# A change to a kernel

A Trainium2 kernel in raw Bass. Each change is traced through the code before it is run; then its result is given, and at the end why.

## The inputs

From the reference program:

~~~python
kernel_name = 'mk_dlrm_tower_d1_rec_r8_1eb9c9'
~~~

The reference program's inputs, by name, type and shape:

~~~text
dense_ctx: float32 [1024, 16]
ids: int32 [1024, 39]
tbl_0: float32 [125000, 16]
tbl_1: float32 [1000, 16]
tbl_2: float32 [1000, 16]
tbl_3: float32 [125000, 16]
tbl_4: float32 [1000, 16]
tbl_5: float32 [125000, 16]
tbl_6: float32 [12500, 16]
tbl_7: float32 [1250, 16]
tbl_8: float32 [1250, 16]
tbl_9: float32 [125000, 16]
tbl_10: float32 [1000, 16]
tbl_11: float32 [1000, 16]
tbl_12: float32 [12500, 16]
tbl_13: float32 [12500, 16]
tbl_14: float32 [12500, 16]
tbl_15: float32 [1000, 16]
tbl_16: float32 [1250, 16]
tbl_17: float32 [125000, 16]
tbl_18: float32 [1000, 16]
tbl_19: float32 [1000, 16]
tbl_20: float32 [125000, 16]
tbl_21: float32 [1000, 16]
tbl_22: float32 [125000, 16]
tbl_23: float32 [1000, 16]
tbl_24: float32 [125000, 16]
tbl_25: float32 [125000, 16]
tbl_26: float32 [12500, 16]
tbl_27: float32 [1000, 16]
tbl_28: float32 [1000, 16]
tbl_29: float32 [125000, 16]
tbl_30: float32 [1000, 16]
tbl_31: float32 [12500, 16]
tbl_32: float32 [1250, 16]
tbl_33: float32 [12500, 16]
tbl_34: float32 [125000, 16]
tbl_35: float32 [12500, 16]
tbl_36: float32 [12500, 16]
tbl_37: float32 [125000, 16]
tbl_38: float32 [125000, 16]
W_top1: float32 [272, 512]
b_top1: float32 [512]
W_top2: float32 [512, 256]
b_top2: float32 [256]
W_top3: float32 [256, 1]
L0_rec_w0: float32 [39, 39, 128]
L0_rec_w1: float32 [39, 64, 128]
L0_rec_w2: float32 [39, 64, 128]
L0_rec_b0: float32 [128]
L0_rec_b1: float32 [128]
L0_rec_b2: float32 [128]
~~~

## The kernel

This version passes the check below.

~~~python
import concourse.bass as bass
from concourse import mybir
FP32 = mybir.dt.float32
FP32R = mybir.dt.float32r
I32 = mybir.dt.int32
ALU = mybir.AluOpType
ACT = mybir.ActivationFunctionType
AX = mybir.AxisListType
B, F, D, S = 1024, 39, 16, 128
HALF = S // 2
CHUNK = 128
CHUNKS = B // CHUNK
QS = 4
SB = CHUNK // QS
N = SB * D
STEPS = CHUNKS * QS
SHIFTS = (F + 1) // 2
SLOTS = S // F
ROWS0 = SLOTS * F
TILES0 = -(-SHIFTS // SLOTS)
LAST0 = (SHIFTS - SLOTS * (TILES0 - 1)) * F
TILES = (F + 1) // 2
LASTT = (F - 2 * (TILES - 1)) * HALF
GT = 2
GROUPS = [(a, a + GT) for a in (*range(0, TILES - 2 * GT, GT), TILES - GT, TILES - 2 * GT)]
NG = len(GROUPS)
TAIL = NG - 2
SPLIT = {1: (0, 2, 3, 5, 6, TAIL), 2: (2, 4, 5, 6, TAIL)}
TWICE = {1: (0, 2, 4, 6), 2: (2, 4, 6)}
POOL_LOWS = {1: (3,), 2: (5,)}
POOL_GROUPS = [(0, 4), (4, TILES0)]
G_FIRST = 2 * NG
G_STEP = 2 * NG
K_FIRST = 2 * len(SPLIT[1])
K_STEP = len(SPLIT[1]) + len(SPLIT[2])
GATHERS = (14, 0, 12, 13)
STORE_AT = 4
POOL0_AT = (5, 9)
PAIRS = (0, 6, 12, TILES)
RELU0_AFTER = 5
RELU2_AFTER = 4
TR_AT = 1
SUM2_AT = 9
SUM01_AT = 6
RING = 8
HRING = 4
J1, J2, DENSE = 512, 256, 16
MN = 512
def rows_of(layer, tile):
    if layer == 0:
        return LAST0 if tile == TILES0 - 1 else ROWS0
    return LASTT if tile == TILES - 1 else S
def is_split(layer, t):
    if layer == 0:
        return False
    g = next(g for g, (a, b) in enumerate(GROUPS) if a <= t < b)
    return g in SPLIT[layer] and (g != TAIL or t == TILES - 1)
def tile_at(layer, t):
    before = [(l, x) for l in range(3) for x in range(TILES if l else TILES0)]
    before = before[:before.index((layer, t))]
    return sum(is_split(*x) == is_split(layer, t) for x in before)
def build(nc, dense, ids, tables, wa, wb, w1, w2, biases, wt1, bt1, wt2, bt2, wt3, ident, out):
    def sb(name, shape, dt=FP32):
        return nc.alloc_sbuf_tensor(name, shape, dt)
    sem = nc.alloc_semaphore
    x0_dram = nc.dram_tensor("x0_scratch", [STEPS, 2 * F, N], FP32).ap()
    ids_all = sb("ids_all", [CHUNK, CHUNKS, F], I32)
    ids_now = sb("ids_now", [CHUNK, F], I32)
    emb = sb("emb", [CHUNK, F * D])
    x0t = sb("x0t", [F, QS, D, SB])
    eye = sb("eye", [128, 128])
    x0_rep = sb("x0_rep", [ROWS0, N])
    x0_shift = sb("x0_shift", [ROWS0, TILES0, N])
    x0_pair = sb("x0_pair", [S, 2, TILES, N])
    direct01 = sb("direct01", [S, 2, N])
    direct2 = sb("direct2", [S, N])
    logit01 = sb("logit01", [S, B])
    logit2 = sb("logit2", [S, B])
    prod_ptr = nc.sbuf_base
    prod = sb("prod", [S, RING, GT, N])
    low = nc.alloc_sbuf_tensor_at("low", [S, RING, GT, N], FP32R, offset=prod_ptr)
    high = sb("high", [S, HRING, GT, N], FP32R)
    kinds = [is_split(l, t) for l in range(3) for t in range(TILES if l else TILES0)]
    n32, nsp = kinds.count(False), kinds.count(True)
    w_32 = sb("w_32", [S, n32, S])
    w_hi = sb("w_hi", [S, nsp, S], FP32R)
    w_lo = sb("w_lo", [S, nsp, S], FP32R)
    bias = sb("bias", [S, 3])
    bias_t1 = sb("bias_t1", [128, J1 // 128])
    bias_t2 = sb("bias_t2", [128, J2 // 128])
    w_t3 = sb("w_t3", [128, J2 // 128])
    stage = prod[:, :, :, :].rearrange("p r g n -> p (r g n)").rearrange("p (t s) -> p t s", s=S)
    STAGE = {0: 0, 1: 2 * TILES0, 2: 2 * TILES0 + TILES}
    even = x0_pair[:, 0, :, :].rearrange("p t n -> p (t n)")
    odd = x0_pair[:, 1, :, :].rearrange("p t n -> p (t n)")
    w_t1 = even[:, 0:3 * J1].rearrange("p (k j) -> p k j", k=3)
    w_t2 = even[:, 3 * J1:3 * J1 + 4 * J2].rearrange("p (k j) -> p k j", k=4)
    dense_t = even[0:DENSE, 3 * J1 + 4 * J2:3 * J1 + 4 * J2 + B]
    y_row = even[0:1, 3 * J1 + 4 * J2 + B:3 * J1 + 4 * J2 + 2 * B]
    dense_in = even[:, 3 * J1 + 4 * J2 + 2 * B:3 * J1 + 4 * J2 + 2 * B + CHUNKS * DENSE].rearrange(
        "p (c f) -> p c f", f=DENSE)
    h1 = odd[:, 0:4 * B].rearrange("p (m b) -> p m b", m=4)
    h2 = odd[:, 4 * B:6 * B].rearrange("p (m b) -> p m b", m=2)
    z_ps = {l: nc.alloc_psum_tensor(f"z{l}_ps", [S, N], FP32) for l in range(3)}
    tr_ps = [nc.alloc_psum_tensor(f"tr{i}_ps", [S, N], FP32) for i in range(2)]
    x_dup = {l: nc.alloc_psum_tensor(f"x{l}_dup", [S, N], FP32) for l in (1, 2)}
    mlp_ps = list(z_ps.values())
    MR = len(mlp_ps)
    s_ids, s_idsc, s_eye, s_dense = sem("ids_loaded"), sem("ids_copied"), sem("eye_loaded"), sem("dense_loaded")
    s_w, s_bias, s_wz = sem("weights_loaded"), sem("biases_loaded"), sem("weights_zeroed")
    s_xz = sem("x0_pads_zeroed")
    s_ws, s_wp = sem("weights_summed"), sem("weights_ready")
    s_emb = sem("emb_gathered")
    s_tr, s_trc, s_scr = sem("transposed"), sem("transposes_copied"), sem("x0_stored")
    s_shift = sem("shifts_loaded")
    s_pair = [[sem(f"pairs_loaded_{p}_{part}") for part in range(len(PAIRS) - 1)] for p in ("even", "odd")]
    s_prod0, s_used0 = sem("layer0_products_ready"), sem("layer0_products_used")
    s_prod, s_used = sem("products_ready"), sem("products_used")
    s_hi, s_lo, s_lo_pool = sem("high_ready"), sem("low_ready_dve"), sem("low_ready_pool")
    s_z = {l: sem(f"z{l}_ready") for l in range(3)}
    s_x = {1: sem("x1_ready"), 2: sem("x2_ready")}
    s_d = {l: sem(f"direct{l}_ready") for l in range(3)}
    s_sum01, s_sum2 = sem("direct01_summed"), sem("direct2_summed")
    s_wt = sem("mlp_weights_loaded")
    s_dtr, s_dtc = sem("dense_transposed"), sem("dense_copied")
    s_m, s_mr = sem("mlp_product_ready"), sem("mlp_relu_done")
    s_out = sem("y_stored")
    s_pe_note, s_pool_note = sem("transposes_begun"), sem("gathers_begun")
    s_sp_note = sem("chunk_loads_begun")
    def layers_of(c, q):
        if c is None:
            return (0, 1)
        return (2,) if q >= QS - 2 and isinstance(c, int) and c == CHUNKS - 1 else (0, 2, 1)
    def number(c, q, layer, n):
        if c is None:
            return n[1] * q
        total = 2 * n[1] + (n[1] + n[2]) * q + (n[1] + n[2]) * QS * c
        if isinstance(c, int) and c == CHUNKS - 1 and q == QS - 1:
            return total - n[1]
        return total + n[2] if layer == 1 else total
    def start_of(c, q, layer):
        return number(c, q, layer, {1: NG, 2: NG}), number(c, q, layer, {l: len(SPLIT[l]) for l in (1, 2)})
    def lows_ready(c, q, layer, g):
        by_pool = g in POOL_LOWS[layer]
        same = {l: [x for x in SPLIT[l] if (x in POOL_LOWS[l]) == by_pool] for l in (1, 2)}
        return (s_lo_pool if by_pool else s_lo,
                number(c, q, layer, {l: len(same[l]) for l in (1, 2)}) + same[layer].index(g) + 1)
    def step_of(c, q, layer):
        return q if c is None else QS * c + (q + (0 if layer == 2 else 2))
    def slot_of(c, q, layer):
        return start_of(c if c is None or layers_of(c, q) == (2,) else 0, q, layer)
    block = nc.Block()
    with block:
        @block.sync
        def _(sp):
            sp.dma_start(ids_all[:, :, :], ids.rearrange("(c p) f -> p c f", p=CHUNK)).then_inc(s_ids, 16)
            sp.dma_start(eye[:, :], ident).then_inc(s_eye, 16)
            sp.wait_ge(s_wz, 1)
            full = ROWS0 * (TILES0 - 1)
            sp.dma_start(stage[0:ROWS0, 0:TILES0 - 1, :],
                         wa[0:full, :].rearrange("(t p) s -> p t s", p=ROWS0)).then_inc(s_w, 16)
            sp.dma_start(stage[0:LAST0, TILES0 - 1, :], wa[full:full + LAST0, :]).then_inc(s_w, 16)
            sp.dma_start(stage[F:ROWS0, TILES0, :], wb[F:ROWS0, :]).then_inc(s_w, 16)
            sp.dma_start(stage[0:ROWS0, TILES0 + 1:2 * TILES0 - 1, :],
                         wb[ROWS0:full, :].rearrange("(t p) s -> p t s", p=ROWS0)).then_inc(s_w, 16)
            sp.dma_start(stage[0:LAST0, 2 * TILES0 - 1, :], wb[full:full + LAST0, :]).then_inc(s_w, 16)
            for l, w in ((1, w1), (2, w2)):
                flat = w.rearrange("h k s -> (h k) s")
                n = S * (TILES - 1)
                sp.dma_start(stage[:, STAGE[l]:STAGE[l] + TILES - 1, :],
                             flat[0:n, :].rearrange("(t p) s -> p t s", p=S)).then_inc(s_w, 16)
                sp.dma_start(stage[0:LASTT, STAGE[l] + TILES - 1, :], flat[n:n + LASTT, :]).then_inc(s_w, 16)
            def row(i, r):
                return x0_dram[i, r, :]
            def load_shifts(i):
                for j in range(SLOTS):
                    tiles = len(range(j, SHIFTS, SLOTS))
                    at = row(i, j)
                    sp.dma_start(x0_shift[j * F:(j + 1) * F, 0:tiles, :],
                                 bass.AP(at.tensor, at.offset, [[N, F], [SLOTS * N, tiles], [1, N]])).then_inc(s_shift, 16)
                    sp.dma_start(x0_rep[j * F:(j + 1) * F, :], x0_dram[i, 0:F, :]).then_inc(s_shift, 16)
            def load_pairs(i, parity):
                for part, (t0, t1) in enumerate(zip(PAIRS, PAIRS[1:])):
                    if not (isinstance(i, int) and i < 2):
                        sp.wait_ge(s_prod, G_STEP * i + (G_FIRST - 2 * G_STEP + (NG if t1 == TILES else t1 // GT)))
                    for j in range(2):
                        tiles = len(range(2 * t0 + j, min(2 * t1, F), 2))
                        at = row(i, 2 * t0 + j)
                        sp.dma_start(x0_pair[j * HALF:(j + 1) * HALF, parity, t0:t0 + tiles, :],
                                     bass.AP(at.tensor, at.offset, [[0, HALF], [2 * N, tiles], [1, N]])
                                     ).then_inc(s_pair[parity][part], 16)
            def chunk(c):
                sp.wait_ge(s_scr, 32 * (c + 1))
                sp.sem_inc(s_sp_note, 1)
                for q in range(QS):
                    i = QS * c + q
                    if not (isinstance(c, int) and i == 0):
                        sp.wait_ge(s_used0, i)
                    load_shifts(i)
                    load_pairs(i, q % 2)
            sp.wait_ge(s_xz, 1)
            chunk(0)
            with sp.Fori(1, CHUNKS) as c:
                chunk(c)
            sp.wait_ge(s_prod, start_of(CHUNKS - 1, QS - 2, 2)[0] + NG)
            sp.dma_start(dense_in, dense.rearrange("(c p) f -> p c f", p=CHUNK)).then_inc(s_dense, 16)
            sp.dma_start(w_t1[:, 0:2, :], wt1[0:2 * S, :].rearrange("(k p) j -> p k j", p=S)).then_inc(s_wt, 16)
            sp.dma_start(w_t1[0:DENSE, 2, :], wt1[2 * S:2 * S + DENSE, :]).then_inc(s_wt, 16)
            sp.dma_start(w_t2, wt2.rearrange("(k p) j -> p k j", p=128)).then_inc(s_wt, 16)
            sp.wait_ge(s_mr, 2 * 4 + 2 * 2 + 2)
            sp.dma_start(out.rearrange("b o -> o b"), y_row[:, :]).then_inc(s_out, 16)
            sp.wait_ge(s_out, 16)
        @block.gpsimd
        def _(pool):
            pool.wait_ge(s_ids, 16)
            def indices(c):
                nc.gpsimd.tensor_copy(ids_now[:, :], ids_all[:, c, :]).then_inc(s_idsc, 1)
                pool.wait_ge(s_idsc, c + 1)
                pool.sem_inc(s_pool_note, 1)
            def gather(f0, f1):
                for f in range(f0, f1):
                    pool.indirect_dma_start(emb[:, f * D:(f + 1) * D], None, tables[f][:, :],
                                            bass.IndirectOffsetOnAxis(ap=ids_now[:, f:f + 1], axis=0)).then_inc(s_emb, 16)
            def store(c):
                pool.wait_ge(s_trc, QS * (c + 1))
                for half in range(2):
                    dst = x0_dram[bass.ds(QS * c, QS), half * F:(half + 1) * F, :]
                    pool.dma_start(dst.rearrange("q f n -> f q n"),
                                   x0t[:, :, :, :].rearrange("f q d b -> f q (d b)")).then_inc(s_scr, 16)
            def products0(step, part):
                if part == 0:
                    pool.wait_ge(s_shift, 2 * SLOTS * 16 * (step + 1))
                a, b = POOL_GROUPS[part]
                nc.gpsimd.tensor_tensor(x0_shift[:, a:b, :], x0_shift[:, a:b, :],
                                        x0_rep[:, :].unsqueeze(1).to_broadcast([ROWS0, b - a, N]),
                                        ALU.mult).then_inc(s_prod0, 1)
            def low_parts(l, g, c, q):
                sg, sk = slot_of(c, q, l)
                k = SPLIT[l].index(g)
                slot = (sg + g) % RING
                pool.wait_ge(s_hi, start_of(c, q, l)[1] + k + 1)
                nc.gpsimd.tensor_tensor(low[:, slot, :, :], prod[:, slot, :, :],
                                        high[:, (sk + k) % HRING, :, :].bitcast(FP32), ALU.subtract).then_inc(s_lo_pool, 1)
            def body(c, q, f0, f1, next_step=None):
                slots = [(l, g) for l in layers_of(c, q) if l for g in range(NG)]
                for n, (l, g) in enumerate(slots):
                    if g in POOL_LOWS[l]:
                        low_parts(l, g, c, q)
                    if l == 1 and g == STORE_AT and c is not None and q == TR_AT and not (
                            isinstance(c, int) and c == CHUNKS - 1):
                        store(c + 1)
                    if l == 1 and g in POOL0_AT and next_step is not None:
                        products0(next_step, POOL0_AT.index(g))
                    gather(f0 + (f1 - f0) * n // len(slots), f0 + (f1 - f0) * (n + 1) // len(slots))
            def chunk(c):
                at = 0 if isinstance(c, int) and c == CHUNKS - 1 else F - sum(GATHERS[:2])
                for q in range(QS):
                    if isinstance(c, int) and (c == CHUNKS - 1 or c == CHUNKS - 2 and q >= 2):
                        n = 0
                    else:
                        n = GATHERS[q]
                    if q == 2:
                        at = 0
                        if n:
                            pool.wait_ge(s_tr, QS * (c + 2))
                            pool.wait_ge(s_emb, 16 * F * (c + 2))
                            indices(c + 2)
                    k = QS * c + (q + 3)
                    body(c, q, at, at + n, None if isinstance(k, int) and k >= STEPS else k)
                    at += n
            indices(0)
            gather(0, F)
            store(0)
            for part in range(len(POOL_GROUPS)):
                products0(0, part)
            body(None, 0, 0, 0, 1)
            pool.wait_ge(s_tr, QS)
            pool.wait_ge(s_emb, 16 * F)
            indices(1)
            body(None, 1, 0, F - sum(GATHERS[:2]), 2)
            with pool.Fori(0, CHUNKS - 2) as c:
                chunk(c)
            chunk(CHUNKS - 2)
            chunk(CHUNKS - 1)
        @block.tensor
        def _(pe):
            def transposes(c):
                pe.wait_ge(s_emb, 16 * F * (c + 1))
                rows = emb[:, :].rearrange("b (f d) -> b d f", d=D)
                for r in range(4):
                    if not (isinstance(c, int) and c == 0 and r < 2):
                        pe.wait_ge(s_trc, 4 * c + r - 1)
                    pe.sem_inc(s_pe_note, 1)
                    for d in range(4):
                        last = nc.tensor.transpose(tr_ps[r % 2][0:F, d * CHUNK:(d + 1) * CHUNK],
                                                   rows[:, 4 * r + d, :], eye[:, :])
                    last.then_inc(s_tr, 1)
            def layer(l, c, q, step):
                g0, k0 = start_of(c, q, l)
                sg, sk = slot_of(c, q, l)
                if l == 2:
                    pe.wait_ge(s_d[l], step + 1)
                elif not (isinstance(step, int) and step == 0):
                    pe.wait_ge(s_d[l], step)
                if l == 0:
                    for g, (a, b) in enumerate(POOL_GROUPS):
                        pe.wait_ge(s_prod0, len(POOL_GROUPS) * step + g + 1)
                        for t in range(a, b):
                            n = rows_of(l, t)
                            last = nc.tensor.matmul(z_ps[l][:, :], w_32[0:n, tile_at(l, t), :], x0_shift[0:n, t, :],
                                                    start=(t == 0), stop=(t == TILES0 - 1))
                    last.then_inc(s_used0, 1)
                    return
                k = 0
                left = sum((3 if rows_of(l, t) > HALF else 2) if is_split(l, t) else 1
                           for t in range(TILES))
                first = [True]
                def product(w, p):
                    nonlocal left
                    left -= 1
                    last = nc.tensor.matmul(z_ps[l][:, :], w, p, start=first[0], stop=(left == 0))
                    first[0] = False
                    return last
                for g, (a, b) in enumerate(GROUPS):
                    slot = (sg + g) % RING
                    if g in SPLIT[l]:
                        hslot = (sk + k) % HRING
                        if g == TAIL:
                            pe.wait_ge(s_prod, g0 + g + 1)
                            for t in range(a, b - 1):
                                product(w_32[0:rows_of(l, t), tile_at(l, t), :], prod[0:rows_of(l, t), slot, t - a, :])
                            at = tile_at(l, b - 1)
                            pe.wait_ge(s_hi, k0 + k + 1)
                            product(w_lo[0:LASTT, at, :], high[0:LASTT, hslot, 0, :])
                            pe.wait_ge(*lows_ready(c, q, l, g))
                            last = product(w_hi[:, at, :], high[:, hslot, 0, :])
                        else:
                            pe.wait_ge(s_hi, k0 + k + 1)
                            for t in range(a, b):
                                n, at = rows_of(l, t), tile_at(l, t)
                                product(w_hi[0:n, at, :], high[0:n, hslot, t - a, :])
                                product(w_lo[0:n, at, :], high[0:n, hslot, t - a, :])
                            pe.wait_ge(*lows_ready(c, q, l, g))
                            for t in range(a, b):
                                n, at = rows_of(l, t), tile_at(l, t)
                                last = product(w_hi[0:n, at, :], low[0:n, slot, t - a, :])
                        k += 1
                    else:
                        pe.wait_ge(s_prod, g0 + g + 1)
                        for t in range(a, b):
                            n, at = rows_of(l, t), tile_at(l, t)
                            last = product(w_32[0:n, at, :], prod[0:n, slot, t - a, :])
                    last.then_inc(s_used, 1)
            pe.wait_ge(s_eye, 16)
            transposes(0)
            pe.wait_ge(s_wp, 1)
            for step in range(2):
                layer(0, None, step, step)
                layer(1, None, step, step)
            def body(c, q):
                for l in layers_of(c, q):
                    layer(l, c, q, step_of(c, q, l))
                    if l == 0 and q == TR_AT and not (isinstance(c, int) and c == CHUNKS - 1):
                        transposes(c + 1)
            with pe.Fori(0, CHUNKS - 1) as c:
                for q in range(QS):
                    body(c, q)
            for q in range(QS):
                body(CHUNKS - 1, q)
            pe.wait_ge(s_dense, 16)
            for r in range(2):
                for j in range(4):
                    last = nc.tensor.transpose(tr_ps[r][0:DENSE, j * CHUNK:(j + 1) * CHUNK],
                                               dense_in[:, 4 * r + j, :], eye[:, :])
                last.then_inc(s_dtr, 1)
            pe.wait_ge(s_wt, 48)
            pe.wait_ge(s_d[2], STEPS + 1)
            pe.wait_ge(s_dtc, 2)
            pe.wait_ge(s_sum01, STEPS + 2)
            pe.wait_ge(s_sum2, STEPS + 1)
            n = 0
            for nb in range(B // MN):
                cols = slice(nb * MN, (nb + 1) * MN)
                for m in range(J1 // 128):
                    if n >= MR:
                        pe.wait_ge(s_mr, n - MR + 1)
                    ps = mlp_ps[n % MR]
                    js = slice(m * 128, (m + 1) * 128)
                    nc.tensor.matmul(ps[:, :], w_t1[:, 0, js], logit01[:, cols], start=True, stop=False)
                    nc.tensor.matmul(ps[:, :], w_t1[:, 1, js], logit2[:, cols], start=False, stop=False)
                    nc.tensor.matmul(ps[:, :], w_t1[0:DENSE, 2, js], dense_t[:, cols],
                                     start=False, stop=True).then_inc(s_m, 1)
                    n += 1
            for nb in range(B // MN):
                cols = slice(nb * MN, (nb + 1) * MN)
                pe.wait_ge(s_mr, 4 * (nb + 1))
                for m in range(J2 // 128):
                    pe.wait_ge(s_mr, n - MR + 1)
                    js = slice(m * 128, (m + 1) * 128)
                    for k in range(4):
                        last = nc.tensor.matmul(mlp_ps[n % MR][:, :], w_t2[:, k, js], h1[:, k, cols],
                                                start=(k == 0), stop=(k == 3))
                    last.then_inc(s_m, 1)
                    n += 1
            for nb in range(B // MN):
                cols = slice(nb * MN, (nb + 1) * MN)
                pe.wait_ge(s_mr, 8 + 2 * (nb + 1))
                pe.wait_ge(s_mr, n - MR + 1)
                for k in range(2):
                    last = nc.tensor.matmul(mlp_ps[n % MR][0:1, :], w_t3[:, k:k + 1], h2[:, k, cols],
                                            start=(k == 0), stop=(k == 1))
                last.then_inc(s_m, 1)
                n += 1
        @block.scalar
        def _(act):
            with nc.allow_non_contiguous_dma("one column of biases"):
                for l in range(3):
                    act.dma_start(bias[:, l:l + 1], biases[l].unsqueeze(1)).then_inc(s_bias, 16)
                act.dma_start(bias_t1[:, :], bt1.rearrange("(m p) -> p m", p=128)).then_inc(s_bias, 16)
                act.dma_start(bias_t2[:, :], bt2.rearrange("(m p) -> p m", p=128)).then_inc(s_bias, 16)
                act.dma_start(w_t3[:, :], wt3.rearrange("(m p) o -> p (m o)", p=128)).then_inc(s_bias, 16)
            def copy_transposes(c):
                if not (isinstance(c, int) and c == 0):
                    act.wait_ge(s_scr, 32 * c)
                for r in range(4):
                    act.wait_ge(s_tr, 4 * c + r + 1)
                    nc.scalar.copy(x0t[:, :, 4 * r:4 * r + 4, :],
                                   tr_ps[r % 2][0:F, :].rearrange("f (d q b) -> f q d b", d=4, q=QS)).then_inc(s_trc, 1)
            def round_high(l, g, c, q):
                g0, k0 = start_of(c, q, l)
                sg, sk = slot_of(c, q, l)
                k = SPLIT[l].index(g)
                a, b = GROUPS[g]
                n = S
                act.wait_ge(s_prod, g0 + g + 1)
                if not (c is None and sk + k < HRING):
                    act.wait_ge(s_used, g0 + g - groups_back(c, q, l, g, HRING) + 1)
                if g == TAIL:
                    nc.scalar.copy(high[0:LASTT, (sk + k) % HRING, 0, :],
                                   prod[0:LASTT, (sg + g) % RING, b - 1 - a, :]).then_inc(s_hi, 1)
                else:
                    nc.scalar.copy(high[0:n, (sk + k) % HRING, 0:b - a, :],
                                   prod[0:n, (sg + g) % RING, 0:b - a, :]).then_inc(s_hi, 1)
            def groups_back(c, q, l, g, back):
                before = (1,) * q if c is None else (1, 2) if q == QS - 1 and layers_of(c, q) == (2,) else (1,)
                order = [(y, x) for y in before + layers_of(c, q) if y for x in range(NG)]
                here = at = max(n for n, x in enumerate(order) if x == (l, g))
                while back:
                    at -= 1
                    back -= order[at][1] in SPLIT[order[at][0]]
                assert at >= 0
                return here - at
            def relus(l, step, parity, groups=None):
                if l == 0:
                    act.wait_ge(s_used0, step + 1)
                else:
                    act.wait_ge(s_used, groups)
                first = isinstance(step, int) and step == 0
                if l < 2:
                    if not first:
                        act.wait_ge(s_prod, NG if l == 0 and isinstance(step, int) and step == 1
                                    else G_STEP * step + (G_FIRST + (-2 * G_STEP if l == 0 else NG - G_STEP)))
                    nc.scalar.activation(x_dup[l + 1][0:HALF, :], z_ps[l][0:HALF, :], ACT.Relu, bias=bias[0:HALF, l:l + 1])
                    nc.scalar.activation(x_dup[l + 1][HALF:S, :], z_ps[l][0:HALF, :], ACT.Relu,
                                         bias=bias[0:HALF, l:l + 1]).then_inc(s_x[l + 1], 1)
                    act.wait_ge(s_sum01, step + 1)
                    nc.scalar.activation(direct01[l * HALF:(l + 1) * HALF, parity, :], z_ps[l][HALF:S, :], ACT.Relu,
                                         bias=bias[HALF:S, l:l + 1]).then_inc(s_d[l], 1)
                else:
                    act.wait_ge(s_sum2, step + 1)
                    nc.scalar.activation(direct2[:, :], z_ps[l][:, :], ACT.Relu, bias=bias[:, l:l + 1]).then_inc(s_d[l], 1)
            act.wait_ge(s_bias, 96)
            copy_transposes(0)
            relus(0, 0, 0)
            for g in SPLIT[1]:
                round_high(1, g, None, 0)
            relus(1, 0, 0, NG)
            relus(0, 1, 1)
            for g in SPLIT[1]:
                round_high(1, g, None, 1)
            def body(c, q):
                start = start_of(c, q, 2)[0]
                layers = layers_of(c, q)
                for g in range(NG):
                    if g == RELU0_AFTER and 0 in layers:
                        relus(0, QS * c + (q + 2), q % 2)
                        if q == TR_AT and not (isinstance(c, int) and c == CHUNKS - 1):
                            copy_transposes(c + 1)
                    if g in SPLIT[2]:
                        round_high(2, g, c, q)
                if 1 in layers or q == QS - 2:
                    relus(1, QS * c + (q + 1), (q + 1) % 2, start)
                for g in range(NG if 1 in layers else 0):
                    if g == RELU2_AFTER:
                        relus(2, QS * c + q, q % 2, start + NG)
                    if g in SPLIT[1]:
                        round_high(1, g, c, q)
                if 1 not in layers:
                    relus(2, QS * c + q, q % 2, start + NG)
            with act.Fori(0, CHUNKS - 1) as c:
                for q in range(QS):
                    body(c, q)
            for q in range(QS):
                body(CHUNKS - 1, q)
            act.wait_ge(s_prod, start_of(CHUNKS - 1, QS - 2, 2)[0] + NG)
            for r in range(2):
                act.wait_ge(s_dtr, r + 1)
                nc.scalar.copy(dense_t[:, r * MN:(r + 1) * MN], tr_ps[r][0:DENSE, :]).then_inc(s_dtc, 1)
            n = 0
            for dst, b_col, m_tiles in ((h1, bias_t1, 4), (h2, bias_t2, 2)):
                for nb in range(B // MN):
                    for m in range(m_tiles):
                        act.wait_ge(s_m, n + 1)
                        nc.scalar.activation(dst[:, m, nb * MN:(nb + 1) * MN], mlp_ps[n % MR][:, :], ACT.Relu,
                                             bias=b_col[:, m:m + 1]).then_inc(s_mr, 1)
                        n += 1
            for nb in range(B // MN):
                act.wait_ge(s_m, n + 1)
                nc.scalar.copy(y_row[:, nb * MN:(nb + 1) * MN], mlp_ps[n % MR][0:1, :]).then_inc(s_mr, 1)
                n += 1
        @block.vector
        def _(dve):
            for t in (TILES0 - 1, TILES0):
                nc.vector.memset(stage[:, t, :], 0.0)
            nc.vector.memset(stage[:, 2 * TILES0 - 1, :], 0.0).then_inc(s_sum2, 1)
            nc.vector.memset(stage[:, STAGE[1] + TILES - 1, :], 0.0).then_inc(s_d[2], 1)
            nc.vector.memset(stage[:, STAGE[2] + TILES - 1, :], 0.0).then_inc(s_wz, 1)
            nc.vector.memset(x0_shift[:, TILES0 - 1, :], 0.0).then_inc(s_sum01, 2)
            nc.vector.memset(x0_pair[HALF:S, :, TILES - 1, :], 0.0).then_inc(s_xz, 1)
            dve.wait_ge(s_w, 9 * 16)
            nc.vector.tensor_tensor(stage[0:ROWS0, 0:TILES0, :], stage[0:ROWS0, 0:TILES0, :],
                                    stage[0:ROWS0, TILES0:2 * TILES0, :], ALU.add).then_inc(s_ws, 1)
            dve.wait_ge(s_ws, 1)
            def weights_of(split):
                for l in range(3):
                    n = ROWS0 if l == 0 else S
                    for t in range(TILES if l else TILES0):
                        if is_split(l, t) == split:
                            yield stage[0:n, STAGE[l] + t, :], (slice(0, n), tile_at(l, t))
            for raw, at in weights_of(False):
                nc.vector.tensor_copy(w_32[at], raw)
            for raw, at in weights_of(True):
                last = nc.vector.tensor_copy(w_hi[at], raw)
            last.then_inc(s_ws, 1)
            dve.wait_ge(s_ws, 2)
            for raw, at in weights_of(True):
                last = nc.vector.tensor_tensor(w_lo[at], raw, w_hi[at].bitcast(FP32), ALU.subtract)
            last.then_inc(s_ws, 1)
            dve.wait_ge(s_ws, 3)
            for l in (1, 2):
                at = tile_at(l, TILES - 1)
                last = nc.vector.tensor_copy(w_hi[HALF:S, at, :], w_hi[0:HALF, at, :])
            last.then_inc(s_wp, 1)
            dve.wait_ge(s_wp, 1)
            ring = prod[:, :, :, :].rearrange("p r g n -> p (r g) n")
            def products(l, g, groups, c, q, step, parity):
                g0, _ = start_of(c, q, l)
                sg, _ = slot_of(c, q, l)
                a, b = GROUPS[g][0], GROUPS[g + groups - 1][1]
                if not (c is None and g0 + g + groups <= RING):
                    dve.wait_ge(s_used, g0 + g + groups - RING)
                slot = (sg + g) % RING
                if g == 0:
                    dve.wait_ge(s_x[l], step + 1)
                for part, first_tile in enumerate(PAIRS[:-1]):
                    if l == 1 and a <= first_tile < b:
                        dve.wait_ge(s_pair[parity][part], 16 * (step + 2 - parity))
                nc.vector.tensor_tensor(ring[:, slot * GT:slot * GT + b - a, :], x0_pair[:, parity, a:b, :],
                                        x_dup[l][:, :].unsqueeze(1).to_broadcast([S, b - a, N]),
                                        ALU.mult).then_inc(s_prod, groups)
            def low_parts(l, g, c, q):
                _, k0 = start_of(c, q, l)
                sg, sk = slot_of(c, q, l)
                k = SPLIT[l].index(g)
                a, b = GROUPS[g]
                n = S
                slot = (sg + g) % RING
                dve.wait_ge(s_hi, k0 + k + 1)
                if g == TAIL:
                    hs = (sk + k) % HRING
                    nc.vector.tensor_tensor(high[HALF:S, hs, 0, :], prod[0:LASTT, slot, b - 1 - a, :],
                                            high[0:LASTT, hs, 0, :].bitcast(FP32), ALU.subtract).then_inc(s_lo, 1)
                    return
                nc.vector.tensor_tensor(low[0:n, slot, 0:b - a, :], prod[0:n, slot, 0:b - a, :],
                                        high[0:n, (sk + k) % HRING, 0:b - a, :].bitcast(FP32), ALU.subtract).then_inc(s_lo, 1)
            def sum_direct(l, src, dst, step, count):
                dve.wait_ge(s_d[l], step + (2 if l == 2 else 1))
                nc.vector.tensor_reduce(dst[:, bass.ds(SB * step, SB)], src.rearrange("p (d b) -> p b d", d=D),
                                        AX.X, ALU.add).then_inc(count, 1)
            def flow(layers, c, q):
                due = []
                for l in layers:
                    if l == 0:
                        continue
                    step, parity = step_of(c, q, l), q % 2
                    g = 0
                    while g < NG:
                        groups = 2 if g in TWICE[l] else 1
                        products(l, g, groups, c, q, step, parity)
                        for at in due:
                            low_parts(*at, c, q)
                        due = [(l, x) for x in range(g, g + groups) if x in SPLIT[l] and x not in POOL_LOWS[l]]
                        g += groups
                        if l == 2 and g == SUM01_AT:
                            sum_direct(1, direct01[:, parity, :], logit01, step, s_sum01)
                        if l == 1 and g == SUM2_AT and c is not None:
                            sum_direct(2, direct2[:, :], logit2, step - 2, s_sum2)
                        if layers == (2,) and q == QS - 1 and g == SUM2_AT:
                            sum_direct(2, direct2[:, :], logit2, step - 1, s_sum2)
                if layers == (2,) and q == QS - 1:
                    sum_direct(2, direct2[:, :], logit2, step, s_sum2)
            flow((0, 1), None, 0)
            flow((0, 1), None, 1)
            def body(c, q):
                flow(layers_of(c, q), c, q)
            with dve.Fori(0, CHUNKS - 1) as c:
                for q in range(QS):
                    body(c, q)
            for q in range(QS):
                body(CHUNKS - 1, q)
def kernel(dense_ctx, ids, W_top1, b_top1, W_top2, b_top2, W_top3,
           L0_rec_w0, L0_rec_w1, L0_rec_w2, L0_rec_b0, L0_rec_b1, L0_rec_b2, **tables):
    import numpy as np
    import concourse.bacc as bacc
    from concourse.bass_utils import run_bass_kernel_spmd
    nc = bacc.Bacc("TRN2", target_bir_lowering=False, num_devices=1)
    arrays = {}
    def given(name, a):
        arrays[name] = np.ascontiguousarray(a)
        return nc.dram_tensor(name, arrays[name].shape, mybir.dt.from_np(arrays[name].dtype), kind="ExternalInput").ap()
    h = np.tile(np.arange(F), SHIFTS)
    k = (h + np.repeat(np.arange(SHIFTS), F)) % F
    w0 = np.asarray(L0_rec_w0)
    args = [given("dense_ctx", dense_ctx), given("ids", ids), [given(f"tbl_{f}", tables[f"tbl_{f}"]) for f in range(F)],
            given("w0_hk", w0[h, k]), given("w0_kh", w0[k, h]), given("w1", L0_rec_w1), given("w2", L0_rec_w2),
            [given("b0", L0_rec_b0), given("b1", L0_rec_b1), given("b2", L0_rec_b2)],
            given("w_top1", W_top1), given("b_top1", b_top1), given("w_top2", W_top2), given("b_top2", b_top2),
            given("w_top3", W_top3), given("identity", np.eye(128, dtype=np.float32))]
    out = nc.dram_tensor("y", (B, 1), FP32, kind="ExternalOutput").ap()
    build(nc, *args, out)
    r = run_bass_kernel_spmd(nc, [arrays], core_ids=[0])
    return r.results[0]["y"]
~~~

## The check

Each version is built for the chip and then run in the instruction-level simulator with its race detector on. The run must end, and the outputs must be finite and agree with the reference within bounds. A version can fail by a data race, a semaphore race, a deadlock, NaN or inf, wrong values, a read of memory that it has not written, or a refusal by the build. The simulator fills memory that was never written with NaN and refuses most reads of bytes that still belong to an earlier tile. The race detector takes semaphore waits and drains, with what follows from them, as order. Queue order serves between TensorE's matmuls and transposes, except in the row-tile case below; on another engine it does not order a compute instruction's write after an earlier compute instruction's read, whatever the distance. It also counts as data races, when nothing orders them, two engines on one PSUM bank and 32-partition quadrant, reads included; two matmuls from different row tiles of one tiling mode into one bank and quadrant; and two Pool instructions in which different Q7 cores both read or both write the same 16 partitions, the cores being counted from each operand's start partition. A wait on an engine's compute instruction covers its earlier compute instructions. Most reads of SBUF or PSUM bytes last written under another tensor's name are refused, padding included.

## Change 1, to the kernel above

~~~diff
--- before.py
+++ after.py
@@ -33,13 +33,14 @@
 G_STEP = 2 * NG
 K_FIRST = 2 * len(SPLIT[1])
 K_STEP = len(SPLIT[1]) + len(SPLIT[2])
-GATHERS = (14, 0, 12, 13)
+GATHERS = (4, 12, 12, 11)
+FIRST_GATHERS = (9, 14)
 STORE_AT = 4
 POOL0_AT = (5, 9)
 PAIRS = (0, 6, 12, TILES)
 RELU0_AFTER = 5
 RELU2_AFTER = 4
-TR_AT = 1
+TR_AT = 0
 SUM2_AT = 9
 SUM01_AT = 6
 RING = 8
@@ -253,13 +254,13 @@
                         products0(next_step, POOL0_AT.index(g))
                     gather(f0 + (f1 - f0) * n // len(slots), f0 + (f1 - f0) * (n + 1) // len(slots))
             def chunk(c):
-                at = 0 if isinstance(c, int) and c == CHUNKS - 1 else F - sum(GATHERS[:2])
+                at = 0 if isinstance(c, int) and c == CHUNKS - 1 else F - sum(GATHERS[:TR_AT + 1])
                 for q in range(QS):
-                    if isinstance(c, int) and (c == CHUNKS - 1 or c == CHUNKS - 2 and q >= 2):
+                    if isinstance(c, int) and (c == CHUNKS - 1 or c == CHUNKS - 2 and q > TR_AT):
                         n = 0
                     else:
                         n = GATHERS[q]
-                    if q == 2:
+                    if q == TR_AT + 1:
                         at = 0
                         if n:
                             pool.wait_ge(s_tr, QS * (c + 2))
@@ -271,13 +272,14 @@
             indices(0)
             gather(0, F)
             store(0)
-            for part in range(len(POOL_GROUPS)):
-                products0(0, part)
-            body(None, 0, 0, 0, 1)
             pool.wait_ge(s_tr, QS)
             pool.wait_ge(s_emb, 16 * F)
             indices(1)
-            body(None, 1, 0, F - sum(GATHERS[:2]), 2)
+            gather(0, FIRST_GATHERS[0])
+            for part in range(len(POOL_GROUPS)):
+                products0(0, part)
+            body(None, 0, *FIRST_GATHERS, 1)
+            body(None, 1, FIRST_GATHERS[1], F - sum(GATHERS[:TR_AT + 1]), 2)
             with pool.Fori(0, CHUNKS - 2) as c:
                 chunk(c)
             chunk(CHUNKS - 2)
~~~

### Trace

1. Hunks in order.
 - Constants: `GATHERS` becomes (4, 12, 12, 11), `FIRST_GATHERS = (9, 14)` is new, and `TR_AT` goes from 1 to 0. `TR_AT` places `transposes(c + 1)` on the tensor queue (tr_ps banks, s_emb, s_tr), `copy_transposes(c + 1)` on the scalar queue (x0t, s_scr, s_trc), and `store(c + 1)` on the Pool queue (x0t, x0_dram, s_trc, s_scr).
 - Pool `chunk(c)`: the starting feature becomes F - sum(GATHERS[:1]) = 35. The index switch moves from q == 2 to q == 1. The stop in chunk CHUNKS - 2 moves to q > 0.
 - Pool prologue: `indices(1)` and 9 gathers move ahead of `products0(0, ...)`. Then body(None, 0) gathers 9..14 and body(None, 1) gathers 14..35.

2. Gather counts. Does each chunk get exactly 39? Chunk 1 gets 9 + 5 + 21 = 35 in the prologue, then 4 in loop trip c=0 at q=0. Chunk c+2 gets 12 + 12 + 11 = 35 in q=1..3 of trip c, plus 4 in q=0 of the next trip. In chunk(6), q=0 issues the last 4 for chunk 7 and then n = 0. In chunk(7) n = 0 everywhere. The totals agree, and no index leaves 0..38.

3. Prologue ordering. `store(0)` waits s_trc >= 4, then `pool.wait_ge(s_tr, QS)` holds until the four transposes have read emb. `pool.wait_ge(s_emb, 16 * F)` = 624 shows all reads of ids_now finished before `indices(1)` rewrites it. `indices` itself waits s_idsc >= 2 before gathering. Could chunk 1 increments of s_emb satisfy the tensor queue's 624 wait early? They are issued only after s_tr = 4, which lies behind that wait, so they cannot.

4. Prologue products. `products0(0, part)` waits s_shift >= 2*3*16 = 96. The loads come from SP `chunk(0)` after s_scr >= 32, which `store(0)` supplies. The nine gathers between them touch emb, ids_now and the tables, and neither x0_shift nor x0_rep. The two `products0` parts still cover tiles 0..4 and 4..TILES0, so this move is harmless.

5. Group counts for the loop. TILES = 20 and GT = 2 give GROUPS (0,2)...(14,16),(18,20),(16,18). Hence NG = 10 and TAIL = 8. SPLIT[1] = (0,2,3,5,6,8) has six members and SPLIT[2] = (2,4,5,6,8) has five. In the first loop trip, c=0 q=0, `layers_of` gives (0, 2, 1). Pool `slots` therefore has 20 entries: layer 2 groups 0..9 at n=0..9, then layer 1 groups at n=10..19.

6. Where do the four remaining chunk 1 gathers fall? The end bound is 35 + 4*(n+1)//20, so one gather follows at each of n = 4, 9, 14 and 19. `store(c + 1)` sits at l == 1, g == 4, which is n=14, and is written before that entry's `gather`. At that point only features 35 and 36 would be issued, while 37 and 38 follow in program order. The store waits `s_trc, QS * (c + 1)` called with c+1 = 1, so s_trc >= 8.

7. Who raises s_trc from 4 to 8? `copy_transposes(1)` on the scalar queue does, and it needs s_tr >= 5 to begin. Only `transposes(1)` supplies that, and it opens with `pe.wait_ge(s_emb, 16 * F * (c + 1))` at c=1, which is 1248. With 39 + 37 gathers the semaphore reaches 1216. The missing 32 belong to gathers queued behind the Pool wait. This is a cycle: Pool store → s_trc → copies → s_tr → transposes → s_emb → Pool gathers.

8. Does Pool even reach n=14? At n=5, `low_parts(2, 5, ...)` runs because POOL_LOWS[2] = (5,). For c=0, q=0, l=2, `start_of` gives k0 = 12, and group 5 has k = 2, so Pool waits s_hi >= 15. The scalar body at q=0 rounds groups 2 and 4, bringing s_hi to 14. At g = 5, `if g == RELU0_AFTER` comes first: it runs `relus(0, 2, 0)` and then, since q == TR_AT, `copy_transposes(1)`. Only after that does it reach `round_high(2, 5, ...)`. The copies wait on s_tr >= 5.

9. Tensor queue at that moment: body(0, 0) does `layer(0, ...)` and immediately calls `transposes(c + 1)`, because q == TR_AT. It stops at s_emb >= 1248. Pool at n=5 has issued only the gather from n=4, feature 35. That is 36 gathers for chunk 1, so s_emb is at most 16*75 = 1200. Pool waits for s_hi = 15, the scalar queue for s_tr = 5, and the tensor queue for s_emb = 1248. Step 7's cycle is thus preceded by this tighter one, and step 8 corrects the place of the stop to n=5.

10. Could anything else break the cycle? `.then_inc(s_emb, 16)` appears only in the Pool `gather`. s_hi is raised only in `round_high`, and s_tr only in `transposes`. The vector queue raises none of them. Under the old constants, the 14 gathers of q=0 all preceded q=1, where `transposes`, `copy_transposes` and `store` were placed and GATHERS[1] was 0. That separation is gone, because GATHERS[0] = 4 now shares q with TR_AT.

11. Any earlier fault on the way? `copy_transposes(1)` would wait s_scr >= 32, already reached by `store(0)`, before rewriting x0t, so x0t is guarded. The emb writes for chunk 1 follow s_tr = 4. In the prologue layer steps 0 and 1 need `products0` of steps 0 and 1. Both are issued, and `body(None, 1, ..., 2)` covers step 2, so layer 0 at step 2 completes as well. No race or operand rule is met first.

12. Weighing: the wait cycle in steps 8 and 9 holds on every schedule, in the first loop trip, before any output is written. No data race or unwritten read precedes it. The forecast is a run that stops with the tensor, scalar and Pool queues waiting on each other.

Verdict before the run: it deadlocks (chance of passing: 2 in 100).

### Result

The version deadlocked.

~~~text
DeadlockException: Deadlock detected!
simulate(): machine quiescent with 8 timeline(s) still parked — deadlock:
  Core 0: PE waits for PL, PL waits for ACT, ACT waits for PE.
  The program has branches, so an instruction said to be still to come may never run.
  Core 0: PE is stuck at I-3741 (FusedRegOps, just before kernel.py:297): emb_gathered (Sem110) is 1200 and must be >= 1248. PL I-618 (DMACopy, kernel.py:223) adds 16 on each pass of its loop, and PL is stuck in that loop at I-624; 42 more instructions would add to it.
  Core 0: PL is stuck at I-624 (TensorTensor, kernel.py:243): high_ready (Sem125) is 14 and must be >= 15. ACT I-2405 (TensorCopy, kernel.py:444) adds 1 on each pass of its loop, and ACT is stuck in that loop at I-2439; 75 more instructions would add to it.
  Core 0: ACT is stuck at I-2439 (TensorCopy, kernel.py:429): transposed (Sem111) is 4 and must be >= 5. PE I-1095 (Matmult, kernel.py:297) would add 1, but comes 5 instructions after I-3741, where PE is stuck; 3 more instructions would add to it.
  Core 0: SP is stuck at I-107 (DMACopy, kernel.py:190): products_ready (Sem123) is 28 and must be >= 30. DVE I-3086 (TensorTensor, kernel.py:570) adds 1 on each pass of its loop, and DVE is stuck in that loop at I-3124; 91 more instructions would add to it.
  Core 0: DVE is stuck at I-3124 (TensorTensor, kernel.py:570): products_used (Sem124) is 20 and must be >= 21. PE I-1127 (Matmult, kernel.py:323) w
~~~

## Trying a fix

Steps 8 and 9 hold: PE at `emb_gathered` 1200 of 1248, PL at `high_ready` 14 of 15, ACT at `transposed` 4 of 5. `GATHERS[0] = 4` set it off beside `TR_AT = 0`. A repair must issue all 39 gathers before that body, also covering step 7's store cycle.

~~~diff
--- before.py
+++ after.py
@@ -34,5 +34,5 @@
 K_FIRST = 2 * len(SPLIT[1])
 K_STEP = len(SPLIT[1]) + len(SPLIT[2])
-GATHERS = (4, 12, 12, 11)
+GATHERS = (0, 12, 13, 14)
 FIRST_GATHERS = (9, 14)
 STORE_AT = 4
~~~

The prologue now issues 9 + 5 + 25 = 39 gathers for chunk 1, and q = 1 to 3 issue 12 + 13 + 14 = 39 for each later chunk. The q = 0 body issues none, so transposes need nothing behind a Pool wait there. Waits before reuse of `emb` and `ids_now` remain. The remaining risk is a fault in the earlier store position that the deadlock hid; the recounted waits show none. Chance of passing: 89 in 100.

The patched version passed the check.

The pass confirms that nothing in the earlier transposes, copies and store faults once `GATHERS[0]` is 0; the patched version was not run on a chip. The patch cures the cycle. "A repair must issue all 39 gathers before that body" is too strong: gathers issued up to slot n = 4 of that body, ahead of Pool's wait at n = 5, would do too. Given up are the gathers in q = 0; the prologue's second body and q = 2 and 3 issue more.

## Why change 1 failed

A queue stopped at a wait does not issue what follows it: the message places PE's next increment of `transposed` after the instruction where PE is stuck. Before the change, GATHERS[1] = 0 kept gathers out of the quarter that held the transposes, copies and store. The Trainium skill's page "Debugging Trainium Hangs" lists an unsatisfiable set of semaphore waits as a cause of hangs, so a chip would hang too (not run).

The trace in hindsight. The forecast was right, and steps 8 and 9 decided it. Step 7's stop at the store is a real cycle in the code but is never reached; step 8 already corrects it. One slip is in step 3: "until the four transposes have read emb". The code issues 16 transposes, and `s_tr` counts four groups of four; the conclusion stands. The pass bears out steps 3 and 4: the prologue moves bring no fault of their own.

To carry over. When a change moves a consumer earlier or its producers later, count how many producer instructions its wait needs and check that none of them sits in program order behind a wait that depends, directly or through other queues, on that consumer.
